# A change to a kernel

A Trainium2 kernel in raw Bass. Each change is traced through the code before it is run; then its result is given, and at the end why.

## The inputs

From the reference program:

~~~python
kernel_name = 'mk_gnn_ffn_d2_gnn_r8_c04f3a'
~~~

The reference program's inputs, by name, type and shape:

~~~text
x: float32 [1250, 768]
src: int32 [20000]
dst: int32 [20000]
L0_gnn_W0: float32 [768, 768]
L0_gnn_al0: float32 [12, 64]
L0_gnn_ar0: float32 [12, 64]
L0_gnn_b0: float32 [768]
L0_gnn_W1: float32 [768, 768]
L0_gnn_al1: float32 [12, 64]
L0_gnn_ar1: float32 [12, 64]
L0_gnn_b1: float32 [768]
L0_gnn_W2: float32 [768, 768]
L0_gnn_al2: float32 [1, 768]
L0_gnn_ar2: float32 [1, 768]
L0_gnn_b2: float32 [768]
L0_ffn_router_w: float32 [8, 768]
L0_ffn_w1: float32 [8, 256, 768]
L0_ffn_w2: float32 [8, 768, 256]
L1_gnn_W1: float32 [768, 2048]
L1_gnn_a1_src: float32 [4, 512]
L1_gnn_a1_dst: float32 [4, 512]
L1_gnn_b1: float32 [2048]
L1_gnn_W2: float32 [2048, 768]
L1_gnn_a2_src: float32 [1, 768]
L1_gnn_a2_dst: float32 [1, 768]
L1_gnn_b2: float32 [768]
L1_ffn_Wg: float32 [768, 8]
L1_ffn_W1: float32 [8, 768, 384]
L1_ffn_b1: float32 [8, 384]
L1_ffn_W2: float32 [8, 384, 768]
L1_ffn_b2: float32 [8, 768]
~~~

## The kernel

This version passes the check below. Parts that the changes do not touch are left out, as marked.

~~~python
from contextlib import ExitStack
import numpy as np
import concourse.bass as bass
from concourse import mybir
F32 = mybir.dt.float32
BF16 = mybir.dt.bfloat16
I16 = mybir.dt.int16
I32 = mybir.dt.int32
ALU = mybir.AluOpType
ACT = mybir.ActivationFunctionType
AX = mybir.AxisListType
N = 1250
P = 125
T = N // P
HALF = N // 2
HT = T // 2
E = 20000
EP = 125
PER = 4
GROUPS = E // (PER * EP)
C = 768
CK = C // 128
EX = 8
NONE = -1.0e30
TINY = 1.0e-30
EPS = 1e-5
RING = 4
YG = 3
SLOPE = 0.2
ST = 128
MAX_TILES = (2 * N) // ST + EX
MIN_TILES = -(-2 * N // ST)
# ... lines 33 to 42 stand in the diff
        w = -(-(total - at) // (parts - n))
        w += w % 2 if at + w < total else 0
        out.append((at, w))
        at += w
    return out
class Step:
    def __init__(self, eng, sem):
        self.eng, self.sem, self.base, self.k = eng, sem, 0, 0
    def add(self, instruction):
        instruction.then_inc(self.sem, 1)
        self.k += 1
    def wait(self):
        self.eng.wait_ge(self.sem, self.base + self.k)
    def enter(self, i, per_round):
        self.kept = self.base + self.k
        self.base, self.k, self.per = self.kept + i * per_round, 0, per_round
    def leave(self, rounds):
        assert self.k == self.per, (self.k, self.per)
        self.base, self.k = self.kept + rounds * self.per, 0
class Gat:
    def __init__(self, name, heads, width, k_tiles, prep, spill, add_z, signals, before):
        self.inner = before if before is not None and before.batched else None
        self.name, self.H, self.D, self.KT = name, heads, width, k_tiles
        self.F = heads * width
        self.K = k_tiles * 128
        self.prep, self.spill, self.add_z = prep, spill, add_z
        self.batched = width == 64
        self.groups = [(g, min(4, k_tiles - g)) for g in range(0, k_tiles, 4)]
        if spill:
            self.chunks = [(h * width, width) for h in range(heads)]
            self.ring = 2
        else:
            self.chunks = [(0, self.F // 2), (self.F // 2, self.F // 2)]
            self.ring = 4 if self.batched else 2
        self.cols = [(0, width + 1)] if self.batched else [(0, width // 2), (width // 2, width // 2 + 1)]
        bias = prep == "elu"
        self.vectors = 48 if bias else 32
        G, NC, of = len(self.groups), len(self.chunks), [(heads + 1) // 2, heads // 2]
        banks = 2 * heads if self.batched else T * heads
        own = not self.batched
        laid = heads - own
        of_dma = [n - own * (u == 0) for u, n in enumerate(of)]
        told = 0 if heads == 1 else 1
        self.totals = dict(
            w_in=[16] * 2, v_in=self.vectors, scored=T, x_in=[16 * HT * (not spill and self.inner is None)] * 2, x_free=T, half_prep=T, mid=T, prepped=T, tp_ready=G * T, xt_ready=G * T,
# ... lines 88 to 95 stand in the diff
        if before is not None:
            for k in self.totals:
                had, more = before.since[k], before.totals[k]
                self.since[k] = [x + y for x, y in zip(had, more)] if isinstance(had, list) else had + more
        self.el_spread = signals["el_spread"]
        self.r_first = signals["r_first"]
        self.r_spread = signals["r_spread"]
        self.row1_sb = signals["row1_sb"]
        self.row2_sb = signals["row2_sb"]
        self.w_in = signals["w_in"]
        self.v_in = signals["v_in"]
        self.scored = signals["scored"]
        self.scaled = signals["scaled"]
        self.relued = signals["relued"]
        self.t_ready = signals["t_ready"]
        self.added = signals["added"]
        self.rb2_in = signals["rb2_in"]
        self.er_in = signals["er_in"]
        self.r2_in = signals["r2_in"]
        self.x_in = signals["x_in"]
        self.x_free = signals["x_free"]
        self.half_prep = signals["half_prep"]
        self.mid = signals["mid"]
        self.prepped = signals["prepped"]
        self.tp_ready = signals["tp_ready"]
        self.xt_ready = signals["xt_ready"]
        self.zp_ready = signals["zp_ready"]
        self.z_ready = signals["z_ready"]
        self.ones = signals["ones"]
        self.spilled = signals["spilled"]
        self.elt_ready = signals["elt_ready"]
        self.elt_sb = signals["elt_sb"]
        self.el_out = signals["el_out"]
# ... lines 129 to 132 left out
        self.r_out = signals["r_out"]
        self.rb_in = signals["rb_in"]
# ... lines 135 to 142 left out
class Moe:
    def __init__(self, name, inner, balanced, bias, sem):
        self.name, self.I, self.IC, self.balanced, self.bias = name, inner, inner // 128, balanced, bias
# ... lines 146 to 178 left out
            self.b2_in = s("b2_in")
            self.gt_ready = s("gt_ready")
            self.gt_sb = s("gt_sb")
            self.gb_ready = s("gb_ready")
            self.gb_free = s("gb_free")
        self.y_done = s("y_done")
        self.stored = s("stored")
def graph_transformer(nc, A, out):
    ctx = ExitStack()
    with ctx:
        sems = []
        def sem(name):
            s = ctx.enter_context(nc.semaphore(name))
            sems.append(s)
            return s
        def sb(name, shape, dt=F32):
            return ctx.enter_context(nc.sbuf_tensor(name, shape, dt))
        AT = sb("edge_counts", [P, T, N], I16)
        MB = sb("no_edge_bias", [P, T, N], BF16)
        ident = sb("ident", [128, 128])
        noti = sb("not_ident", [P, P], BF16)
        elr = sb("elr", [P, T * 24])
        el2 = sb("el2", [P, T * 12])
        el8 = sb("el8", [P, T * 12])
        spread = sb("spread", [P + 1, P])
        small = sb("small", [128, 256])
        ARENA = 38400
        arena = sb("arena", [128, ARENA])
        def carve(at, parts, width):
            assert at + width <= ARENA, (at, width)
            return arena[0:parts, at:at + width]
        P_AT, P_W = 0, 12500
# ... lines 211 to 216 stand in the diff
        MADE_AT = KEPT_AT + 304
        YG_AT = MADE_AT + 2 * 2048
        assert YG_AT + YG * 2 * C + CK * 2 * P + 384 <= ACC_AT
        Ph = [carve(P_AT + h * T * HALF, P, T * HALF).rearrange("p (s d) -> p s d", s=T) for h in range(2)]
        psum = ctx.enter_context(nc.psum_tensor("psum", [128, 8 * 512], F32))
        banks = [psum[:, i * 512:(i + 1) * 512] for i in range(8)]
        def dram(name, shape, dt=F32):
            return nc.dram_tensor(name, shape, dt, kind="Internal").ap()
        el_rows = dram("el_rows", (24, N))
        r_rows = dram("r_rows", (12, 2 * T, P))
        z_heads = dram("z_heads", (4, N, 512))
        raw3 = dram("raw3", (N, 2048))
        x2 = dram("x2", (N, C))
        xn_rows = dram("xn_rows", (N, C))
        y_rows = dram("y_rows", (MAX_TILES * ST, C))
        by_tile = lambda a: a.rearrange("(t p) f -> p t f", p=P)
        over = lambda row, parts=P: row.partition_broadcast(parts)
        signals = dict(
            w_in=[sem("w_in0"), sem("w_in1")],
            v_in=sem("v_in"),
            el_spread=sem("el_spread"),
            r_first=sem("r_first"),
            r_spread=sem("r_spread"),
            row1_sb=sem("row1_sb"),
            row2_sb=sem("row2_sb"),
            scaled=sem("scaled"),
            scored=sem("scored"),
            relued=sem("relued"),
            t_ready=sem("t_ready"),
            added=sem("added"),
            rb2_in=[sem("rb2_in0"), sem("rb2_in1")],
            er_in=[sem("er_in0"), sem("er_in1")],
# ... lines 249 to 267 left out
            r_out=[sem("r_out0"), sem("r_out1")],
            rb_in=[sem("rb_in0"), sem("rb_in1")],
            z_in=[sem("z_in0"), sem("z_in1")],
            e_ready=sem("e_ready"),
            leaned=sem("leaned"),
            p_ready=sem("p_ready"),
            p_free=sem("p_free"),
            ag_ready=sem("ag_ready"),
            out_done=sem("out_done"),
            stored=[sem("stored0"), sem("stored1")],
        )
        layers = []
        for args in [
            ("g0", 12, 64, CK, "ln", False, True),
            ("g1", 12, 64, CK, "elu", False, True),
            ("g2", 1, C, CK, "elu", False, True),
            ("g3", 4, 512, CK, "ln", True, False),
            ("g4", 1, C, 16, "elu", False, False),
        ]:
            layers.append(Gat(*args, signals, layers[-1] if layers else None))
        moes = [Moe("m0", 256, True, False, sem), Moe("m1", 384, False, True, sem)]
        for n, L in enumerate(layers):
            L.W, L.al, L.ar = [(A["L0_gnn_W0"], A["L0_gnn_al0"], A["L0_gnn_ar0"]),
                               (A["L0_gnn_W1"], A["L0_gnn_al1"], A["L0_gnn_ar1"]),
                               (A["L0_gnn_W2"], A["L0_gnn_al2"], A["L0_gnn_ar2"]),
                               (A["L1_gnn_W1"], A["L1_gnn_a1_src"], A["L1_gnn_a1_dst"]),
                               (A["L1_gnn_W2"], A["L1_gnn_a2_src"], A["L1_gnn_a2_dst"])][n]
            L.src = [A["x"], None, None, None, raw3][n]
            L.src_bias = [None, A["L0_gnn_b0"], A["L0_gnn_b1"], None, A["L1_gnn_b1"]][n]
            L.dst = raw3
            L.w_sb = carve(P_AT, 128, L.KT * L.F).rearrange("p (k f) -> p k f", k=L.KT)
            at = S_AT
            if L.spill:
# ... lines 301 to 312 stand in the diff
            if L.batched:
# ... lines 314 to 322 stand in the diff
            if L.batched:
                L.erb = [carve(at + u * N, P, N) for u in range(2)]
                at += 2 * N
                L.r2 = [carve(at + half * 3 * HALF, P + 1, 3 * HALF).rearrange("p (u d) -> p u d", u=3) for half in range(2)]
                at += 6 * HALF
                L.ex = [carve(at + u * HALF, P, HALF) for u in range(4)]
                L.elt = carve(at, 24, N)
# ... lines 330 to 335 stand in the diff
                L.e = [carve(at + u * HALF, P, HALF) for u in range(2)]
                at += 2 * HALF
                L.m = [carve(at + u * HALF, P, HALF) for u in range(2)]
                at += 2 * HALF
            if L.H > 1:
                L.junk = carve(at, P, HALF).bitcast(BF16)
                at += HALF
                width = HT * 64 if L.batched else L.D
                L.og = [carve(at + u * width, P, width) for u in range(2)]
                at += 2 * width
                L.rt = [carve(at + u * P, 2 * T, P) for u in range(2)]
                at += 2 * P
            else:
                assert at <= ACC_AT
            if L.spill:
                L.elt = carve(at, 24, N)
            if L.batched:
                L.z = carve(Z_AT, P, T * L.H * 65).rearrange("p (t h f) -> p t h f", t=T, h=L.H)
                L.z_ones = L.z[:, :, :, 64:65]
            elif L.spill:
                L.zh = [carve(Z_AT + u * T * 513, P, T * 513).rearrange("p (t f) -> p t f", t=T) for u in range(2)]
                held = (L.H - 1) * L.D
                L.stage = [carve(ACC_AT + u * held, P, held).rearrange("p (h f) -> p h f", h=L.H - 1) for u in range(2)]
            else:
                L.z = carve(Z_AT, P, T * (C + 1)).rearrange("p (t f) -> p t f", t=T)
                L.z_ones = L.z[:, :, C:C + 1]
            L.elr = elr[:, 0:T * 2 * L.H].rearrange("p (t h) -> p t h", t=T)
            L.el2 = el2[:, 0:T * L.H].rearrange("p (t h) -> p t h", t=T)
            L.el8 = el8[:, 0:T * L.H].rearrange("p (t h) -> p t h", t=T)
        for n, M in enumerate(moes):
            M.res, M.raw_bias = [(A["x"], A["L0_gnn_b2"]), (x2, A["L1_gnn_b2"])][n]
            layers[2 + 2 * n].moe = M
            M.dst = [x2, out][n]
# ... lines 369 to 382 left out
            assert at <= Z_AT and xt_late + 2 * CK * P <= P_AT + T * HALF
# ... lines 384 to 391 left out
            assert Z_END + 3 * C + P + ST <= S_AT
# ... lines 393 to 410 left out
            M.rows = carve(at + LIST, ST, 1).bitcast(I32)
            at += LIST + 1
            M.onesq = carve(at, P, P)
            assert at + P <= MADE_AT
            at = MADE_AT
# ... lines 416 to 431 left out
            M.in_row = carve(Z_AT, P, 2 * T * ST).rearrange("p (s k) -> p s k", s=2 * T)
            M.yg = [[carve(YG_AT + (2 * v + k) * C, P, C) for k in range(2)] for v in range(YG)]
        G0 = S_AT
        iota = carve(G0, P, N // 2).bitcast(I16)
        at = G0 + HALF
# ... lines 437 to 453 left out
        oh_s = [carve(at + u * HALF, EP, N // 2).bitcast(BF16) for u in range(PER)]
        at += PER * HALF
# ... lines 456 to 459 left out
        a_blk = [carve(at + u * N, P, N) for u in range(2)]
        cuts = split(N, 3)
        CUT = (HALF + 1) // 2
# ... lines 463 to 474 left out
        def graph_sync(e):
            e.dma_start(ident[:, :], A["ident"]).then_inc(gs["in"], 16)
            e.dma_start(iota, over(A["nodes"])).then_inc(gs["in"], 16)
# ... lines 478 to 481 left out
        def load_projection(e, L, part):
            rows = slice(part * L.KT // 2, (part + 1) * L.KT // 2)
            e.dma_start(L.w_sb[:, rows, :], L.W.rearrange("(k p) f -> p k f", p=128)[:, rows, :]).then_inc(L.w_in[part], 16)
        def load_vectors(e, L):
            for u, r in enumerate((L.al, L.ar)):
                e.dma_start(L.al_b[u].rearrange("p h d -> p (h d)"), over(r.rearrange("h d -> (h d)"))).then_inc(L.v_in, 16)
            if L.src_bias is not None:
                e.dma_start(L.xbias, over(L.src_bias)).then_inc(L.v_in, 16)
        def load_residual(e, L, M):
            e.wait_ge(L.r_ready, L.since["r_ready"] + 1)
            e.dma_start(M.wr, M.router.rearrange("(k p) e -> p k e", p=128)).then_inc(M.c_in, 16)
            e.dma_start(M.rbias, over(M.raw_bias)).then_inc(M.c_in, 16)
            e.dma_start(M.lanes, over(A["lanes"])).then_inc(M.c_in, 16)
            e.dma_start(M.order, over(A["order"])).then_inc(M.c_in, 16)
            e.dma_start(M.steps, over(A["steps"])).then_inc(M.c_in, 16)
            e.dma_start(M.node, A["node_ids"]).then_inc(M.c_in, 16)
            e.dma_start(M.before, A["before"]).then_inc(M.c_in, 16)
            if M.bias:
                e.dma_start(M.b1, A["L1_b1"]).then_inc(M.c_in, 16)
            with e.Fori(0, HT) as i:
                for u in range(2):
                    t = 2 * i + u
                    e.wait_ge(L.out_done, L.since["out_done"] + t + 1)
                    e.dma_start(M.rawt[u], by_tile(M.res)[:, t, :]).then_inc(M.x_in[u], 16)
        def gat_sync(e, L):
            if not L.spill:
                load_vectors(e, L)
            if not L.spill and L.inner is None:
                with e.Fori(0, HT) as i:
                    for u in range(2):
                        t = 2 * i + u
                        e.wait_ge(L.x_free, L.since["x_free"] + t + 1)
                        e.dma_start(L.xin[u], by_tile(L.src)[:, t, :]).then_inc(L.x_in[u], 16)
            if L.H == 1:
                load_residual(e, L, L.moe)
                return
            e.wait_ge(L.elt_sb, L.since["elt_sb"] + 3)
            e.dma_start(el_rows[0:2 * L.H, :], L.elt[0:2 * L.H, :]).then_inc(L.el_out, 16)
            e.wait_ge(L.el_out, L.since["el_out"] + 16)
            def load_el(h, u):
                e.dma_start(L.elb[u], over(el_rows[h, :])).then_inc(L.elb_in[u], 16)
            def load_er(h, u):
                e.dma_start(L.erb[u], over(el_rows[h + L.H, :])).then_inc(L.er_in[u], 16)
# ... lines 525 to 537 stand in the diff
                        apart(e)
                    for v in range(3):
                        e.dma_start(L.r2[half][P:P + 1, v, :],
                                    r_rows[h, T + half * HT:T + (half + 1) * HT, :].rearrange("(o t) p -> o (t p)", o=1)
                                    ).then_inc(L.r2_in[half], 16)
                    if half == 0 and more:
                        load_el(h + 2, u)
            def move_r(h, u, i):
                e.wait_ge(L.rt_sb, L.since["rt_sb"] + h)
                e.dma_start(r_rows[h, :, :], L.rt[u]).then_inc(L.r_out[u], 16)
                e.wait_ge(L.r_out[u], L.since["r_out"][u] + 16 * (i + u))
                apart(e)
                e.dma_start(L.rb[u], over(r_rows[h, :, :].rearrange("(r t) p -> r (t p)", r=2))).then_inc(L.rb_in[u], 16)
            def load_z(h, u):
                e.dma_start(L.zh[u][:, :, 0:L.D], by_tile(z_heads[h, :, :])).then_inc(L.z_in[u], 16)
            if L.batched:
                load_el(0, 0)
            load_el(1, 1)
            if L.batched:
                load_er(0, 0)
                load_er(1, 1)
# ... lines 559 to 565 stand in the diff
                with e.Fori(1, L.H // 2 - 1) as i:
                    for u in range(2):
                        rows_of(2 * i + u, u, i, True)
                for u in range(2):
                    rows_of(L.H - 2 + u, u, L.H // 2 - 1, False)
                return
            if L.spill:
                for u in range(2):
                    e.wait_ge(L.spilled[u], L.since["spilled"][u] + 16 * HT)
                e.wait_ge(L.ones, L.since["ones"] + 1)
            load_z(1, 1)
            move_r(1, 1, 0)
            with e.Fori(1, L.H // 2) as i:
                for u in range(2):
                    h = 2 * i + u
                    e.wait_ge(L.r_ready, L.since["r_ready"] + h - 1)
                    load_el(h, u)
                    e.wait_ge(L.p_free, L.since["p_free"] + 2 * h)
                    load_z(h, u)
                    e.wait_ge(L.e_ready, L.since["e_ready"] + 2 + 2 * T * (h - 1))
                    apart(e)
                    move_r(h, u, i)
        def span(e, M, x):
            return (e.value_load(M.span[0:1, bass.ds(x, 1)], min_val=0, max_val=MAX_TILES),
                    e.value_load(M.span[0:1, bass.ds(x + EX, 1)], min_val=0, max_val=MAX_TILES))
        def all_tiles(e, M):
            return e.value_load(M.span[0:1, 2 * EX - 1:2 * EX], min_val=1, max_val=MAX_TILES)
        def moe_sync(e, M, following):
            def load_w(x, u):
                e.dma_start(M.w1s[u], M.w1[x, :, :].rearrange("(k p) i -> p k i", p=128)).then_inc(M.w_in[u], 16)
                e.dma_start(M.w2s[u], M.w2[x, :, :].rearrange("(k p) f -> p k f", p=128)).then_inc(M.w_in[u], 16)
            e.wait_ge(y_clear, 16 * (MAX_TILES - MIN_TILES))
            load_w(0, 0)
# ... lines 599 to 615 left out
            if following is not None:
# ... lines 617 to 621 left out
            if following is not None:
# ... lines 623 to 643 left out
        def gat_to_gat(e, L, following):
            e.wait_ge(L.p_free, L.since["p_free"] + 2 + 2 * L.H - 1)
            load_projection(e, following, 0)
            if following.KT * following.F > T * HALF:
                p_is_free(e, L)
            load_projection(e, following, 1)
            if following.inner is None:
# ... lines 651 to 668 left out
        def gat_gpsimd(e, L):
            def store(h):
                for half in range(2):
                    for d in range(HT):
                        j = half * HT + d
                        e.wait_ge(L.out_done, L.since["out_done"] + 2 + T * h + j + 1)
                        e.dma_start(by_tile(L.dst)[:, j, bass.ds(h * L.D, L.D)],
                                    L.og[j % 2][:, 0:L.D]).then_inc(L.stored[j % 2], 16)
            if L.spill:
                with e.Fori(0, L.H) as h:
                    store(h)
        def moe_gpsimd(e, M):
# ... lines 681 to 685 left out
            at = bass.IndirectOffsetOnAxis(ap=M.rows, axis=0)
            e.tensor_copy(M.rows, M.list[:, 0:1]).then_inc(M.rows_ready, 1)
# ... lines 688 to 690 left out
            with e.Fori(0, n) as g:
                e.wait_ge(M.xg_in, 16 * g + 16)
                apart(e)
                e.tensor_copy(M.rows, M.list[:, bass.ds(g + 1, 1)]).then_inc(M.rows_ready, 1)
# ... lines 695 to 700 left out
            for t in range(T):
                if t >= YG:
                    e.wait_ge(M.y_done, t - YG + 1)
                for k in range(2):
                    at = bass.IndirectOffsetOnAxis(ap=M.slot_i[:, k * T + t:k * T + t + 1], axis=0)
# ... lines 706 to 782 left out
        def block_exponents(j):
            mid = (5 + 2 * (j % 2)) * 512
            return psum[0:P, mid - CUT:mid - CUT + HALF]
        def gat_tensor(e, L):
            G, NC = len(L.groups), len(L.chunks)
# ... lines 788 to 833 left out
            if L.batched:
# ... lines 835 to 849 left out
                    e.wait_ge(L.z_ready, L.since["z_ready"] + RING + NC * T)
                if g == 2:
                    e.wait_ge(L.elt_sb, L.since["elt_sb"] + 1)
                for t in range(4 * g, min(T, 4 * g + 4)):
                    ins = e.transpose(banks[g % 2][0:2 * L.H, (t % 4) * P:(t % 4 + 1) * P], L.elr[:, t, :], ident[0:P, 0:P])
                ins.then_inc(L.elt_ready, 1)
            def turn_r(h, u):
                e.wait_ge(L.r_ready, L.since["r_ready"] + h + 1)
                before = h if L.batched else h - 1
                if not isinstance(before, int) or before > 0:
                    e.wait_ge(L.rt_sb, L.since["rt_sb"] + before)
                e.transpose(banks[0][0:2 * T, 0:P], small[0:P, 64 + u * 2 * T:64 + (u + 1) * 2 * T], ident[0:P, 0:P]).then_inc(L.rt_ready, 1)
            def aggregate(h, u, i, last):
                if L.spill and not (isinstance(h, int) and h == 0):
                    e.wait_ge(L.z_in[u], L.since["z_in"][u] + 16 * (i + u))
                for half in range(2):
                    for d in range(HT):
                        j = half * HT + d
                        e.wait_ge(L.out_done, L.since["out_done"] + T * h + j + 1)
                        for c, (at, w) in enumerate(L.cols):
                            for s in range(T):
                                if d == 0 and c == 0:
                                    e.wait_ge(L.p_ready, L.since["p_ready"] + 4 + 2 * T * h + half * T + s + 1)
                                ins = e.matmul(banks[2 + 2 * (j % 2) + c][0:P, 0:w], Ph[half][:, s, d * P:(d + 1) * P],
                                               (L.zh[u] if L.spill else L.z)[:, s, at:at + w], start=(s == 0), stop=(s == T - 1))
                        ins.then_inc(L.ag_ready, 1)
                        if j == 1 and not last:
                            turn_r(h + 1, 1 - u)
                        if L.H == 1:
                            for t in NODES_AT.get(j, []):
                                turn_nodes(e, L.moe, t)
                    e.matmul(banks[6][0:1, 0:1], ident[:, 0:1], ident[:, 0:1], start=True, stop=True).then_inc(L.p_free, 1)
            def exponents(h, j):
# ... lines 883 to 889 stand in the diff
                    ins = e.matmul(o[:, at:to], spread[:, :], L.r2[half][:, s % 3, at:to], start=True, stop=True)
                ins.then_inc(L.t_ready, 1)
            def sum_tile(h, half, d, part):
                if d == 0 and part == 0:
                    e.wait_ge(L.out_done, L.since["out_done"] + 2 * h + half + 1)
                if d == 0:
                    e.wait_ge(L.p_ready, L.since["p_ready"] + 4 + 2 * T * h + half * T + (part + 1) * HT)
                for s in range(part * HT, (part + 1) * HT):
                    ins = e.matmul(banks[2 + half][0:P, d * 65:(d + 1) * 65], Ph[half][:, s, d * P:(d + 1) * P], L.z[:, s, h, :],
                                   start=(s == 0), stop=(s == T - 1))
                if d == HT - 1 and part == 1:
                    ins.then_inc(L.ag_ready, 1)
                    e.matmul(banks[1][0:1, 0:1], ident[:, 0:1], ident[:, 0:1], start=True, stop=True).then_inc(L.p_free, 1)
            def batched_head(h, u, first, last):
                for j in range(2 * T):
                    half, s = j // T, j % T
                    if s not in ADD_AT:
                        exponents(h, j)
                    if not (first and half == 0):
                        sum_tile(h if half else h - 1, 1 - half, s // 2, s % 2)
                    if j == TURN_EARLY and not last:
                        turn_r(h + 1, 1 - u)
            if L.batched:
                turn_r(0, 0)
                batched_head(0, 0, True, False)
                batched_head(1, 1, False, False)
                with e.Fori(1, L.H // 2 - 1) as i:
                    for u in range(2):
                        batched_head(2 * i + u, u, False, False)
                batched_head(L.H - 2, 0, False, False)
                batched_head(L.H - 1, 1, False, True)
                for d in range(HT):
# ... lines 922 to 1045 left out
        def gat_scalar(e, L):
            G, NC = len(L.groups), len(L.chunks)
            if L is layers[0]:
# ... lines 1049 to 1062 left out
            def keep(t, u, i):
                for c, (at, w) in enumerate(L.chunks):
                    bank = banks[2 + (u * NC + c) % L.ring]
                    e.wait_ge(L.zp_ready, L.since["zp_ready"] + NC * t + c + 1)
                    if L.spill and c == 1:
                        e.wait_ge(L.scored, L.since["scored"] + t + 1)
                    if L.spill and c == 1 and isinstance(i, int) and i == 0:
# ... lines 1070 to 1072 left out
                    if L.spill and c == 1 and not (isinstance(i, int) and i == 0):
                        e.wait_ge(L.spilled[u], L.since["spilled"][u] + 16 * i)
                    apart(e)
                    if L.batched:
                        o = L.z[:, t, at // 64:(at + w) // 64, 0:64]
                        s = bank[0:P, 0:w].rearrange("p (h f) -> p h f", f=64)
                    elif L.spill:
# ... lines 1080 to 1084 left out
                if L.spill:
# ... lines 1086 to 1097 left out
            if L.spill:
                around(0)
            with e.Fori(1 if L.spill else 0, HT - 1) as i:
# ... lines 1101 to 1104 left out
            if L.spill:
                e.wait_ge(moes[0].stored, 16 * T)
            for g in range(3 if L.H > 1 else 0):
                n = min(4, T - 4 * g)
                e.wait_ge(L.elt_ready, L.since["elt_ready"] + g + 1)
                e.activation(L.elt[0:2 * L.H, 4 * g * P:(4 * g + n) * P], banks[g % 2][0:2 * L.H, 0:n * P], ACT.Copy).then_inc(L.elt_sb, 1)
            if L.batched:
                e.wait_ge(L.el_out, L.since["el_out"] + 16)
            e.wait_ge(L.scaled, L.since["scaled"] + 1)
            if L.spill:
                for u in range(2):
                    e.wait_ge(L.spilled[u], L.since["spilled"][u] + 16 * HT)
            def copy_row1(half):
                e.wait_ge(L.r_spread, L.since["r_spread"] + half + 1)
                at = half * HALF
                e.activation(L.rb[0][:, 0, at:at + 4 * P], banks[0][0:P, 0:4 * P], ACT.Copy)
                e.activation(L.rb[0][:, 0, at + 4 * P:at + HALF], banks[4 + 2 * half][0:P, 0:P], ACT.Copy).then_inc(L.row1_sb, 1)
            def first_exps():
                copy_row1(0)
                exps(0, 0, 0, range(2))
                copy_row1(1)
                exps(0, 0, 0, range(2, ROWS_AT))
                if L.H > 1:
                    rows(1, 1)
                exps(0, 0, 0, range(ROWS_AT, 2 * T))
            def rows(h, u):
                e.wait_ge(L.rt_ready, L.since["rt_ready"] + h + L.batched)
                e.activation(L.rt[u], banks[0][0:2 * T, 0:P], ACT.Copy).then_inc(L.rt_sb, 1)
            def exps(h, u, i, js):
                for j in js:
                    half, s = j // T, j % T
                    e.wait_ge(L.leaned, L.since["leaned"] + 2 * T * h + j + 1)
                    e.wait_ge(L.p_ready, L.since["p_ready"] + 2 * T * h + j + 3)
                    apart(e)
# ... lines 1139 to 1144 stand in the diff
                e.activation(L.r2[half][0:P, s % 3, :], L.erb[u][:, half * HALF:(half + 1) * HALF], ACT.Relu,
                             bias=L.el8[:, s, bass.ds(h, 1)], scale=1.0 - SLOPE).then_inc(L.relued, 1)
            def exponentials(h, j):
                half, s = j // T, j % T
                if s in ADD_AT:
                    e.wait_ge(L.added, L.since["added"] + ADDS * h + of_vector(j) + 1)
                    src = L.ex[j % 4]
                else:
                    e.wait_ge(L.t_ready, L.since["t_ready"] + TURNS * h + j - of_vector(j) + 1)
                    src = block_exponents(j)
                e.wait_ge(L.p_ready, L.since["p_ready"] + 2 * T * h + j + 1)
                apart(e)
                e.activation(L.ex[j % 4], src, ACT.Exp, bias=L.el2[:, s, bass.ds(h, 1)]).then_inc(L.e_ready, 1)
            def batched_head(h, u, i, last):
                for j in range(2 * T):
                    exponentials(h, j)
                    if j == ROWS_EARLY and not last:
                        rows(h + 1, 1 - u)
                    if j + 3 < 2 * T:
                        relu(h, u, i, j + 3)
                    elif not last:
                        relu(h + 1, 1 - u, i + u, j + 3 - 2 * T)
            if L.batched:
                relu(0, 0, 0, 0)
                relu(0, 0, 0, 1)
                relu(0, 0, 0, 2)
                rows(0, 0)
                with e.Fori(0, L.H // 2 - 1) as i:
                    for u in range(2):
                        batched_head(2 * i + u, u, i, False)
                batched_head(L.H - 2, 0, L.H // 2 - 1, False)
                batched_head(L.H - 1, 1, L.H // 2 - 1, True)
# ... lines 1177 to 1181 left out
            rows(2, 0)
# ... lines 1183 to 1185 left out
            rows(L.H - 1, 1)
            exps(L.H - 2, 0, i, range(ROWS_AT, 2 * T))
            exps(L.H - 1, 1, i, range(2 * T))
        def moe_scalar(e, M):
# ... lines 1190 to 1214 left out
            def expert(x):
                lo, hi = span(e, M, x)
                with e.Fori(lo, hi) as g:
# ... lines 1218 to 1223 left out
                    for ci in range(M.IC):
                        src = banks[6][:, ci * ST:(ci + 1) * ST]
                        if M.bias:
                            ins = e.activation(M.ht[:, ci, :], src, ACT.Relu, bias=M.b1[:, bass.ds(x, 1), ci])
# ... lines 1228 to 1248 left out
        def graph_vector(e, st):
# ... lines 1250 to 1289 left out
            for b in range(T):
# ... lines 1291 to 1293 left out
                with e.Fori(lo, hi) as j:
                    for u in range(PER):
                        e.wait_ge(gs["used"], PER * (before + j) + u + 1)
                        apart(e)
                        e.tensor_scalar(oh_d[u], iota[:, b * P:(b + 1) * P], e_t[:, 0, u, bass.ds(j, 1)], None, ALU.is_equal)
                        e.tensor_scalar(oh_s[u], iota, e_t[:, 1, u, bass.ds(j, 1)], None, ALU.is_equal).then_inc(gs["oh"], 1)
# ... lines 1300 to 1327 left out
        def gat_vector(e, st, L):
            e.wait_ge(L.v_in, L.since["v_in"] + L.vectors)
            if L.batched or L.inner is None and not L.spill:
                e.memset(L.z_ones, 1.0).then_inc(L.ones, 1)
            def prep(t, u, i):
                if L.spill:
# ... lines 1334 to 1341 left out
                if L.inner is not None:
                    e.wait_ge(L.x_free, L.since["x_free"] + t + 1)
                    by_head = lambda a: a.rearrange("p (h d) -> p h d", d=64)
                    st.add(e.tensor_tensor(by_head(x), L.inner.z[:, t, :, 0:64], by_head(L.xbias), ALU.add))
# ... lines 1346 to 1355 left out
                st.add(e.tensor_tensor(x, x, L.xbias, ALU.add))
# ... lines 1357 to 1360 left out
            def score(t, u):
                e.wait_ge(L.z_ready, L.since["z_ready"] + RING + len(L.chunks) * (t + 1))
                if not L.batched:
                    for h in range(L.H):
                        zt = L.z[:, t, 0:C] if not L.spill else L.stage[u][:, h - 1, :] if h else L.zh[0][:, t, 0:L.D]
# ... lines 1366 to 1385 left out
            if L.inner is not None:
# ... lines 1387 to 1389 left out
            if L.batched:
# ... lines 1391 to 1411 left out
            if not L.batched:
                if L.inner is not None:
# ... lines 1414 to 1416 left out
            if not L.batched:
# ... lines 1418 to 1420 left out
            e.tensor_scalar(L.el8, L.elr[:, :, 0:L.H], 1.0 - SLOPE, None, ALU.mult).then_inc(L.scaled, 1)
            e.wait_ge(L.scaled, L.since["scaled"] + 1)
            def max_tile(h, u, i, t):
                if t == 0:
                    e.wait_ge(L.elb_in[u], L.since["elb_in"][u] + 16 * (i + (1 if L.batched else u)))
# ... lines 1426 to 1428 left out
            def max_end(h, u):
                er = L.elr[:, :, bass.ds(L.H + h, 1)].rearrange("p t o -> p (t o)")
# ... lines 1431 to 1440 left out
            def max_end_half(half):
                own = slice(half * HT, (half + 1) * HT)
                m, er = mx[:, own], L.elr[:, own, L.H:L.H + 1].rearrange("p t o -> p (t o)")
                a, b = v[0][:, own], v[1][:, own]
                r1, r2 = [small[0:P, 64 + r * T + half * HT:64 + r * T + (half + 1) * HT] for r in range(2)]
                st.wait()
                for g in range(2):
                    st.add(e.tensor_tensor(m, m, part[g][:, own], ALU.max))
# ... lines 1449 to 1456 left out
                e.scalar_tensor_tensor(out=r2, in0=er, scalar=SLOPE, in1=b, op0=ALU.mult, op1=ALU.subtract
                                       ).then_inc(L.r_ready if half else L.r_first, 1)
            def copy_row2(half):
                e.wait_ge(L.r_spread, L.since["r_spread"] + half + 1)
                st.wait()
                at = half * HALF
                st.add(e.tensor_copy(L.rb[0][:, 1, at:at + 4 * P], banks[1][0:P, 0:4 * P]))
                st.wait()
                e.tensor_copy(L.rb[0][:, 1, at + 4 * P:at + HALF], banks[5 + 2 * half][0:P, 0:P]).then_inc(L.row2_sb, 1)
            def lean(h, u, i, j):
# ... lines 1467 to 1470 left out
                if h > 0 and j == 0:
                    e.wait_ge(L.rb_in[u], L.since["rb_in"][u] + 16 * (i + u))
                e.wait_ge(L.e_ready, L.since["e_ready"] + 2 * T * h + j + 1)
                cols = slice(half * HALF, (half + 1) * HALF)
                e.scalar_tensor_tensor(out=L.m[j % 2], in0=L.rb[u][:, 0, cols], scalar=L.el8[:, s, h:h + 1], in1=L.rb[u][:, 1, cols],
                                       op0=ALU.add, op1=ALU.max).then_inc(L.leaned, 1)
            def weights(h, j):
# ... lines 1478 to 1481 left out
                counts = AT[:, s, half * HALF:(half + 1) * HALF]
                if L.batched:
                    e.scalar_tensor_tensor(out=Ph[half][:, s, :], in0=L.ex[j % 4], scalar=2.0, in1=counts,
# ... lines 1485 to 1489 left out
            def finish(h, half, tiles=range(HT)):
                rd = rds[half if L.batched else 0]
                if L.batched:
# ... lines 1493 to 1508 left out
                for d in tiles:
                    j = half * HT + d
                    e.wait_ge(L.ag_ready, L.since["ag_ready"] + T * h + j + 1)
                    last = banks[2 + 2 * (j % 2) + 1][0:P, 0:L.cols[1][1]]
                    den = last[:, L.cols[1][1] - 1:L.cols[1][1]]
# ... lines 1514 to 1517 left out
                    if L.H > 1:
                        e.wait_ge(L.stored[j % 2], L.since["stored"][j % 2] + 16 * (HT * h + j // 2))
                    for c, (at, w) in enumerate(L.cols):
                        w -= c
                        src = banks[2 + 2 * (j % 2) + c][0:P, 0:w]
                        if L.H == 1:
                            ins = e.scalar_tensor_tensor(out=L.moe.acc[:, j, at:at + w], in0=src, scalar=rd[:, 1:2],
                                                         in1=L.moe.rawt[j % 2][:, at:at + w], op0=ALU.mult, op1=ALU.add)
                        else:
                            ins = e.tensor_scalar(L.og[j % 2][:, at:at + w], src, rd[:, 1:2], None, ALU.mult)
                    ins.then_inc(L.out_done, 1)
            def ready_nodes(j):
                M, u = L.moe, j % 2
                x = M.rawt[u]
                if j == 0:
                    e.wait_ge(M.c_in, 128 if M.bias else 112)
                e.wait_ge(M.x_in[u], 16 * (j // 2 + 1))
                st.add(e.tensor_tensor(x, x, M.rbias, ALU.add))
                st.wait()
                if L.add_z:
                    st.add(e.tensor_tensor(x, x, L.z[:, j, 0:C], ALU.add))
                    st.wait()
            def norm_nodes(j):
                M, u = L.moe, j % 2
                x = M.acc[:, j, :]
                e.wait_ge(L.out_done, L.since["out_done"] + 2 + j + 1)
                norm_a(e, st, x, u, M.half_prep)
                if 1 < j + 1 < T:
                    ready_nodes(j + 1)
                e.wait_ge(M.xt_ready, 2 * j + 1)
                e.wait_ge(M.xn_out[u], 16 * (j // 2 + 1))
                norm_b(e, st, M.xn[u], x, u, M.mid, j + 1, M.prepped)
# ... lines 1550 to 1560 stand in the diff
                        if j < T:
                            max_tile(1, 1, 0, j)
                            if j == T - 1:
                                max_end(1, 1)
                        else:
                            max_tile(2, 0, 1, j - T)
                    elif more and j % 2 == 0:
                        max_tile(h + 2, u, i + 1, j // 2)
                    if more and j == 2 * T - 1:
                        max_end(h + 2, u)
                    weights(h, j)
                    if j + 3 < 2 * T and (j + 3) % T in ADD_AT:
                        add_r2(h, u, i, j + 3)
                    if not first and j in (1, T + 1):
                        finish(h - 1, j // T)
            FIN = 3 if L.batched else 2 * HT
            if L.batched:
                for t in range(T):
                    max_tile(0, 0, 0, t)
                max_end(0, 0)
            else:
                for half in range(2):
                    max_part(2, range(half * HT, (half + 1) * HT))
                    max_end_half(half)
                if L.spill:
                    st.add(e.memset(L.zh[0][:, :, L.D:L.D + 1], 1.0))
                    e.memset(L.zh[1][:, :, L.D:L.D + 1], 1.0).then_inc(L.ones, 1)
                copy_row2(0)
            FINISH_AT = {3: [0], 7: [1], T - 1: range(2, HT)} if L.H > 1 else {3: [0], 7: [1]}
            def head(h, u, first, last, i):
                at = 0
                lean(h, u, i, 0)
                for j in range(2 * T):
# ... lines 1594 to 1604 left out
                    if before is not None and j % T in FINISH_AT:
# ... lines 1606 to 1608 left out
            if L.batched:
# ... lines 1610 to 1644 left out
        def moe_vector(e, st, M):
# ... lines 1646 to 1679 left out
            most = -(-N // ST)
# ... lines 1681 to 1728 left out
            if M is moes[0]:
# ... lines 1730 to 1764 left out
def kernel(**inputs):
# ... lines 1766 to 1774 left out
    a["nodes"] = np.arange(N, dtype=np.int16)
# ... lines 1776 to 1779 left out
    a["node_ids"] = np.ascontiguousarray(np.tile(np.arange(N).reshape(T, P).T, (1, 2))).astype(np.float32)
# ... lines 1781 to 1784 left out
    out = nc.dram_tensor("out_x", (N, C), F32, kind="ExternalOutput").ap()
# ... lines 1786 to 1788 left out
~~~

## The check

Each version is built for the chip and then run in the instruction-level simulator with its race detector on. The run must end, and the outputs must be finite and agree with the reference within bounds. A version can fail by a data race, a semaphore race, a deadlock, NaN or inf, wrong values, a read of memory that it has not written, or a refusal by the build. The simulator fills memory that was never written with NaN and refuses most reads of bytes that still belong to an earlier tile.

## Change 1, to the kernel above

~~~diff
--- before.py
+++ after.py
@@ -33,10 +33,12 @@
 LIST = 32
 DECAY_STEP = 1.0 - 0.9
 BAL_EPS = 0.01
-ADD_AT = [3, 7, 9]
+ADD_AT = [2, 5, 7, 9]
 ADDS, TURNS = 2 * len(ADD_AT), 2 * (T - len(ADD_AT))
 def of_vector(j):
     return sum(v % T in ADD_AT for v in range(j))
+def rectified(j):
+    return j - of_vector(j)
 def split(total, parts):
     out, at = [], 0
     for n in range(parts):
@@ -88,8 +90,8 @@
             zp_ready=NC * T, z_ready=NC * T, ones=1, spilled=[16 * HT * spill] * 2, elt_ready=3 * told, elt_sb=3 * told, scaled=1, el_out=16 * told,
             elb_in=[16 * n for n in of_dma], r_ready=heads, rt_ready=laid, rt_sb=laid, r_out=[16 * n for n in of_dma],
             el_spread=3 * own, r_first=own, r_spread=2 * own, row1_sb=2 * own, row2_sb=2 * own,
-            rb_in=[16 * n * own for n in of_dma], relued=2 * T * heads * self.batched, t_ready=TURNS * heads * self.batched,
-            added=ADDS * heads * self.batched, rb2_in=[16 * n * self.batched for n in of],
+            rb_in=[16 * n * own for n in of_dma], relued=TURNS * heads * self.batched, t_ready=TURNS * heads * self.batched,
+            added=ADDS * heads * self.batched, rb2_in=[32 * n * self.batched for n in of],
             er_in=[16 * n * self.batched for n in of], r2_in=[48 * heads * self.batched] * 2, z_in=[16 * n * spill for n in of_dma], e_ready=2 * T * heads, leaned=2 * T * heads * (not self.batched),
             p_ready=2 * T * heads, p_free=2 * heads, ag_ready=banks, out_done=banks, stored=[8 * banks * (heads > 1 and not self.batched)] * 2)
         self.since = {k: [0, 0] if isinstance(v, list) else 0 for k, v in self.totals.items()}
@@ -211,6 +213,8 @@
         Z_AT, Z_W = P_AT + P_W, 10260
         S_AT = Z_AT + Z_W
         Z_END = Z_AT + T * (C + 1)
+        ROWS_FROM = Z_AT + T * 12 * 65
+        HEADS_AT = ROWS_FROM + 2 * N
         ACC_AT = S_AT + 2 * N + 6 * HALF
         XN_AT = ACC_AT + T * C
         KEPT_AT = Z_AT + T * 513
@@ -301,12 +305,14 @@
                 L.xin = [carve(XN_AT + u * L.K, P, L.K) for u in range(2)]
                 at = YG_AT + YG * 2 * C
             else:
+                if L.inner is not None:
+                    at = HEADS_AT + 2 * N
                 L.xin = [carve(at + u * L.K, P, L.K) for u in range(2)]
                 at += 2 * L.K
             if L.prep == "elu":
                 L.low = [carve(at + u * L.K, P, L.K) for u in range(2)]
                 at += 2 * L.K
-                L.xbias = carve(Z_AT + T * 12 * 65 if L.inner is not None else at, P, L.K)
+                L.xbias = carve(HEADS_AT + 2 * L.F if L.inner is not None else at, P, L.K)
                 at += L.K
             L.xt = [carve(at + u * L.KT * P, 128, L.KT * P).rearrange("p (k n) -> p k n", k=L.KT) for u in range(2)]
             at += 2 * L.KT * P
@@ -314,9 +320,9 @@
                 L.prod = carve(at, P, L.F).rearrange("p (h d) -> p h d", h=L.H)
             else:
                 L.sjunk = carve(at, P, 384).bitcast(BF16)
-            vectors_at = MADE_AT if L.spill else S_AT - 2 * L.F
+            vectors_at = MADE_AT if L.spill else HEADS_AT if L.inner is not None else S_AT - 2 * L.F
             L.al_b = [carve(vectors_at + u * L.F, P, L.F).rearrange("p (h d) -> p h d", h=L.H) for u in range(2)]
-            at = S_AT
+            at = HEADS_AT if L.batched else S_AT
             if L.H > 1:
                 L.elb = [carve(at + u * N, P, N) for u in range(2)]
                 at += 2 * N
@@ -330,6 +336,7 @@
                 at += 4 * HALF
                 L.rb2 = [carve(at + u * N, P, N) for u in range(2)]
                 at += 2 * N
+                L.rb1 = [carve(ROWS_FROM + u * N, P, N) for u in range(2)]
             else:
                 L.rb = [carve(at + u * 2 * N, P, 2 * N).rearrange("p (r d) -> p r d", r=2) for u in range(min(2, L.H))]
                 at += 2 * N * min(2, L.H)
@@ -525,13 +532,14 @@
             def lay_r2(h, u, i, first, more):
                 e.wait_ge(L.rt_sb, L.since["rt_sb"] + h + 1)
                 apart(e)
-                e.dma_start(r_rows[h, T:2 * T, :], L.rt[u][T:2 * T, :]).then_inc(L.r_out[u], 16)
+                e.dma_start(r_rows[h, :, :], L.rt[u]).then_inc(L.r_out[u], 16)
                 e.wait_ge(L.r_out[u], L.since["r_out"][u] + 16 * (i + 1))
                 apart(e)
                 if not isinstance(i, int) or i > 0:
                     e.wait_ge(L.added, L.since["added"] + ADDS * (h - 1))
                     apart(e)
-                e.dma_start(L.rb2[u], over(r_rows[h, T:2 * T, :].rearrange("t p -> (t p)"))).then_inc(L.rb2_in[u], 16)
+                for rows, r in ((L.rb1, 0), (L.rb2, 1)):
+                    e.dma_start(rows[u], over(r_rows[h, r * T:(r + 1) * T, :].rearrange("t p -> (t p)"))).then_inc(L.rb2_in[u], 16)
                 for half in range(2):
                     if not first:
                         e.wait_ge(L.t_ready, L.since["t_ready"] + TURNS * (h - 1) + TURNS // 2 * (half + 1))
@@ -559,7 +567,7 @@
                 lay_r2(0, 0, 0, True, True)
                 lay_r2(1, 1, 0, False, True)
                 def rows_of(h, u, i, more):
-                    e.wait_ge(L.relued, L.since["relued"] + 2 * T * (h - 1))
+                    e.wait_ge(L.relued, L.since["relued"] + TURNS * (h - 1))
                     apart(e)
                     load_er(h, u)
                     lay_r2(h, u, i, False, more)
@@ -883,7 +891,7 @@
                 half, s = j // T, j % T
                 if s == 0:
                     e.wait_ge(L.r2_in[half], L.since["r2_in"][half] + 48 * (h + 1))
-                e.wait_ge(L.relued, L.since["relued"] + 2 * T * h + j + 1)
+                e.wait_ge(L.relued, L.since["relued"] + TURNS * h + rectified(j) + 1)
                 e.wait_ge(L.e_ready, L.since["e_ready"] + 2 * T * h + j + 1)
                 o = block_exponents(j)
                 for at, to in ((0, CUT), (CUT, HALF)):
@@ -1139,6 +1147,8 @@
                     e.activation(L.e[j % 2], L.m[j % 2], ACT.Exp, bias=L.el2[:, s, bass.ds(h, 1)]).then_inc(L.e_ready, 1)
             def relu(h, u, i, j):
                 half, s = j // T, j % T
+                if s in ADD_AT:
+                    return
                 if j == 0:
                     e.wait_ge(L.er_in[u], L.since["er_in"][u] + 16 * (i + 1))
                 apart(e)
@@ -1550,11 +1560,12 @@
             def add_r2(h, u, i, j):
                 half, s = j // T, j % T
                 if j == ADD_AT[0]:
-                    e.wait_ge(L.rb2_in[u], L.since["rb2_in"][u] + 16 * (i + 1))
-                e.wait_ge(L.relued, L.since["relued"] + 2 * T * h + j + 1)
+                    e.wait_ge(L.rb2_in[u], L.since["rb2_in"][u] + 32 * (i + 1))
                 e.wait_ge(L.p_ready, L.since["p_ready"] + 2 * T * h + j + 1)
                 apart(e)
-                e.tensor_tensor(L.ex[j % 4], L.r2[half][0:P, s % 3, :], L.rb2[u][:, half * HALF:(half + 1) * HALF], ALU.add).then_inc(L.added, 1)
+                cols = slice(half * HALF, (half + 1) * HALF)
+                e.scalar_tensor_tensor(out=L.ex[j % 4], in0=L.rb1[u][:, cols], scalar=L.el8[:, s, bass.ds(h, 1)], in1=L.rb2[u][:, cols],
+                                       op0=ALU.add, op1=ALU.max).then_inc(L.added, 1)
             def batched_head(h, u, i, first, more):
                 for j in range(2 * T):
                     if first:
~~~

### Trace

1. Hunks in diff order.
   - ADD_AT becomes [2, 5, 7, 9], so ADDS = 8 and TURNS = 12. `rectified(j)` is new.
   - Totals: `relued` becomes TURNS per head and `rb2_in` becomes 32 per head in its slot.
   - Constants ROWS_FROM and HEADS_AT are added.
   - `L.xin`, `L.xbias` and `L.al_b` move for layers with a batched predecessor, and the head area of batched layers starts at HEADS_AT.
   - `L.rb1` (two slots of N) is carved at ROWS_FROM.
   - `lay_r2` stores all 2T rows of `L.rt[u]` and loads both rb1 and rb2 on `rb2_in[u]`.
   - `rows_of` and the tensor `exponents` wait on the new `relued` counts.
   - `relu` returns for s in ADD_AT.
   - `add_r2` becomes a `scalar_tensor_tensor` over rb1, el8 and rb2 into `L.ex[j % 4]`. It drops its `relued` wait and waits `rb2_in` for 32.

2. Space, in fp32 columns of the arena. Z_AT = 12500, S_AT = 22760, ROWS_FROM = 12500 + 7800 = 20300, HEADS_AT = 22800. For a batched layer: elb ends at 25300, erb at 27800, r2 at 31550, ex at 34050 (elt shares its start), rb2 at 36550, junk at 37175, og at 37815 and rt at 38065. The limit is 38400, so the remaining 335 columns (1340 bytes per partition) suffice. rb1 fills 20300 to 22800 exactly, between z and elb.

3. Do the moved vectors of g1 hit live bytes of g0? `L.al_b` takes 22800 to 24336 and `L.xbias` 24336 to 25104, inside g0's elb. `load_vectors` runs on the sync queue after `lay_r2` of head 11, which waits `rt_sb` for 12. That follows `rt_ready`, which follows `r_ready` from `max_end(11)`, which comes after the last use of elb. The chain closes it. For g1, xin runs 25300 to 26836, low to 28372, the skipped K to 29140, xt to 30640, prod to 31408. That stays below elt at 31550.

4. Does rb1 of g0 hit g0's own al_b at 21224 to 22760, or xin's first 40 columns? The rb1 load follows `rt_sb`, which follows the maxima over el rows computed from the scores, so both are dead by then. g2 takes rb at 22760 to 25260 after its scores have used al_b. Its xt, 29140 to 30640, lies under the later acc, which `finish` writes after the weights are summed.

5. Is the new arithmetic right? `lean` already uses max(rb row 0 + el8, rb row 1), with the same operand kinds on the vector engine. `max_end_half` computes r2 as SLOPE·er minus the maximum. The body of `max_end` is left out, but `move_r` sends both halves of its rows to `lean` in the spill layer. `scalar=L.el8[:, s, bass.ds(h, 1)]` is a [125, 1] operand, as in `e_t[:, 0, u, bass.ds(j, 1)]`. All inputs start at partition 0, so the different-quadrant hang that the Trainium skill's VectorE page describes does not apply.

6. Counts of `relued`. Over 20 steps, `relu` skips j = 2, 5, 7, 9, 12, 15, 17 and 19, leaving 12 = TURNS. For j = 3, `rectified(3)` = 2 and the wait is for 3. The third increment is that of j = 3, after 0 and 1. For j = 18, of_vector(18) = 7, so the wait is for 12, which is that last step. These agree.

7. Counts of `added`. The consumer is the scalar engine: `e.wait_ge(L.added, L.since["added"] + ADDS * h + of_vector(j) + 1)`. For h = 0 the waits are j = 2 for 1, j = 5 for 2, j = 7 for 3 and j = 9 for 4, then j = 12, 15, 17 and 19 for 5 to 8. Does the vector engine supply eight increments?

8. The producer in the vector `batched_head` is:
   `weights(h, j)`
   `if j + 3 < 2 * T and (j + 3) % T in ADD_AT:` / `add_r2(h, u, i, j + 3)`.
   With j from 0, the first step offered is 3, which is no longer in ADD_AT. By hand: j = 2 gives step 5, j = 4 gives 7, j = 6 gives 9, j = 9 gives 12, j = 12 gives 15, j = 14 gives 17 and j = 16 gives 19. Step 2 would need j = −1. Only seven calls are made per head. The earlier list began at 3, which j = 0 served exactly.

9. Could another printed place issue step 2? The loop body stands whole from `for j in range(2 * T):` to the `finish` call, and the diff adds no prelude. The dispatch in the left-out lines after `if L.batched:` is not altered, and with the old list it had no reason to call `add_r2` for step 2.

10. Consequence in head 0 of g0. Scalar runs `exponentials(0, 0)`, `exponentials(0, 1)`, then `exponentials(0, 2)`. There s = 2 is in ADD_AT, so it waits for `added` at 1. The tensor engine does not supply this tile, because `if s not in ADD_AT: exponents` skips it.
    On the vector engine, `weights(0, 0)` and `weights(0, 1)` go through. `weights(0, 2)` then takes `in0=L.ex[j % 4]`, which scalar has yet to write. The wait itself is in left-out lines, yet the multiplication needs the exponential signalled by `e_ready`, whose third increment comes from the stuck activation.
    The first increment of `added` would come from `add_r2(0, …, 5)`, issued on the vector queue only after `weights(0, 2)`. Scalar waits for vector and vector waits for scalar.

11. Does anything break the cycle? The vector queue is strict FIFO, as the Trainium skill's TensorE page gives for that engine, so `add_r2` for step 5 cannot pass the blocked `weights`. Tensor's `exponents(0, 3)` waits `e_ready` for 4, so it stops as well.

12. A second fault sits behind it. `if j == ADD_AT[0]:` guards the only `rb2_in` wait and tests j == 2, which never occurs. The first rb1 and rb2 reads of head 0 would therefore be unordered with their DMA. The first such read is step 5, behind the blocked instruction, so it is not reached.

13. Remaining places. `rb2_in` at 32·(i + 1) matches two loads per slot per head. Reuse of rb1 and rb2 is guarded by `added` at ADDS·(h − 1), meant for eight per head, but head 0 never gets that far.

14. Weighing. Layout, DMA chains and arithmetic hold. The missing step 2 is certain on every schedule and is met in the first head of the first layer. The unguarded row read comes only after it. The forecast is a deadlock between scalar's wait on `added` and vector's wait for the exponential of step 2.

Verdict before the run: it deadlocks (chance of passing: 3 in 100).

### Result

The version deadlocked.

~~~text
DeadlockException: Deadlock detected!
simulate(): machine quiescent with 14 timeline(s) still parked — deadlock:
  Core 0: ACT waits for DVE, DVE waits for ACT.
  The program has branches, so an instruction said to be still to come may never run.
  Core 0: ACT is stuck at I-8785 (RegisterAlu, just before kernel.py:1167): added (Sem112) is 0 and must be >= 1. DVE I-13154 (TensorScalarPtr, kernel.py:1567) would add 1, but comes 2 instructions after I-13151, where DVE is stuck; 83 more instructions would add to it.
  Core 0: DVE is stuck at I-13151 (TensorScalarPtr, kernel.py:1494): e_ready (Sem146) is 4 and must be >= 5. ACT I-8748 (Activation, kernel.py:1167) adds 1 on each pass of its loop, and ACT is stuck in that loop at I-8785; 279 more instructions would add to it.
  Core 0: PL is stuck at I-1209 (EventSemaphore, just before kernel.py:695): m0_c_in (Sem154) is 0 and must be >= 112. SP I-534 (DMACopy, kernel.py:499) would add 16, but comes 236 instructions after I-111, where SP is stuck; 6 more instructions would add to it.
  Core 0: SP is stuck at I-111 (EventSemaphore, just before kernel.py:535): rt_sb (Sem139) is 1 and must be >= 2. ACT I-8932 (Activation, kernel.py:1140) would add 1, but comes 62 instructions after I-8785, where ACT is stuck; 9 more instructions would add to it.
  Core 0: PE is stuck at I-2544 (Matmult, kernel.py:8
~~~

## Trying a fix

Step 8 found this fault. ACT's wait at line 1167 for `added` (Sem112) at 1 is step 2, which no `add_r2` serves. DVE's wait at line 1494 for `e_ready` at 5, held at 4, likely counts two primers plus three exponentials. The printed message is cut at PE.

~~~diff
--- before.py
+++ after.py
@@ -1568,4 +1568,5 @@
                                        op0=ALU.add, op1=ALU.max).then_inc(L.added, 1)
             def batched_head(h, u, i, first, more):
+                add_r2(h, u, i, ADD_AT[0])
                 for j in range(2 * T):
                     if first:
~~~

Each head now issues step 2 before `weights(h, 0)`, then the seven old calls, so `added` gains eight, in the order the scalar engine counts. The call also brings in the `rb2_in` wait, ahead of every read of rb1 and rb2. `L.ex[2]` is free by then, as the `p_ready` wait in `add_r2` covers `weights` of step 18 of the head before, if any. The remaining risk is in the moved areas and the left-out first row of `max_end`, which the deadlock kept from being checked. Chance of passing: 84 in 100.

The patched version passed the check.

The run confirms that the eighth sum per head ends the deadlock, and that the moved areas, the counts and the values, with the left-out body of `max_end`, pass the check; the patched version was not run on a chip. The patch cures the fault and keeps four add steps per half. `weights(h, 0)` now queues behind the `rb2_in` wait. By the printed counts the call could also follow `weights(h, 0)` (not run).

## Why change 1 failed

The rule comes from the lookahead in vector's `batched_head`: it offers only steps 3 to 19, so an entry below 3 in the first half needs a call outside that test. Before the change the smallest entry was 3, which the first trip served, together with the guarded `rb2_in` wait.

A chip would hang too: the waits are in the program, and the Trainium skill's TensorE page gives VectorE and ScalarE strict FIFO queues (not run).

The trace in hindsight. Steps 8 and 10 decided it: step 2 "would need j = −1", and scalar and vector then wait on each other, as the message reports.

Step 11 is false in "`exponents(0, 3)` waits `e_ready` for 4, so it stops". `e_ready` is 4 in the message, so that wait is met. Its `relued` wait of 3 is met too, since steps 0, 1, 3 and 4 were rectified. Of the `e_ready` waits in `exponents`, the first short of its count is that of `exponents(0, 4)`, which needs 5; this follows from the code, since the printed message is cut at PE. Step 10 misses the same head start where it calls the stuck activation's the "third increment" of `e_ready`: with the count at 4, it is the fifth.

Step 9 rested on the left-out dispatch, and the result settles it. Step 5 leaned on the left-out body of `max_end`, which the passing run bears out, and step 10 on the left-out wait in `weights`, which the message confirms.

The second fault in step 12 was real but unreached. The patched version does not have it, because its new call passes `ADD_AT[0]` itself and so meets the guard in every head.

To carry over. When a list of step numbers moves work between engines, run the lookahead loop that issues it from its first trip and check that every entry is reached, the smallest first. Check also any once-per-head wait keyed to that entry.
